# A change to a kernel

A Trainium2 kernel in raw Bass. Each change is traced through the code before it is run; then its result is given, and at the end why.

## The inputs

From the reference program:

~~~python
kernel_name = 'mk_recurrent_d2_jaxref_r4_d6d27f'
~~~

The reference program's inputs, by name, type and shape:

~~~text
L0_attn_x: float32 [4, 1024, 256]
L0_attn_proj_mat: float32 [16, 128]
L0_attn_wq: float32 [256, 256]
L0_attn_bq: float32 [256]
L0_attn_wk: float32 [256, 256]
L0_attn_bk: float32 [256]
L0_attn_wv: float32 [256, 256]
L0_attn_bv: float32 [256]
L0_attn_wo: float32 [256, 256]
L0_attn_bo: float32 [256]
L0_attn_ln1_g: float32 [256]
L0_attn_ln1_b: float32 [256]
L0_attn_w1: float32 [256, 1024]
L0_attn_b1: float32 [1024]
L0_attn_w2: float32 [1024, 256]
L0_attn_b2: float32 [256]
L0_attn_ln2_g: float32 [256]
L0_attn_ln2_b: float32 [256]
L0_ffn_W_r: float32 [256, 256]
L0_ffn_W_k: float32 [256, 256]
L0_ffn_W_v: float32 [256, 256]
L0_ffn_mu_r: float32 [256]
L0_ffn_mu_k: float32 [256]
L1_attn_W_in: float32 [1024, 256]
L1_attn_conv_w: float32 [512, 4]
L1_attn_conv_b: float32 [512]
L1_attn_W_xproj: float32 [48, 512]
L1_attn_W_dt: float32 [512, 16]
L1_attn_b_dt: float32 [512]
L1_attn_A_log: float32 [512, 16]
L1_attn_D_skip: float32 [512]
L1_attn_W_out: float32 [256, 512]
L1_ffn_gate_W: float32 [256, 8]
L1_ffn_gate_b: float32 [8]
L1_ffn_W1: float32 [8, 256, 512]
L1_ffn_b1: float32 [8, 512]
L1_ffn_W2: float32 [8, 512, 256]
L1_ffn_b2: float32 [8, 256]
L1_ffn_ln_gamma: float32 [256]
L1_ffn_ln_beta: float32 [256]
~~~

## The kernel

This version passes the check below. Parts that the changes do not touch are left out, as marked.

~~~python
import numpy as np
from contextlib import ExitStack
import concourse.bass as bass
from concourse import mybir
F32 = mybir.dt.float32
BF16 = mybir.dt.bfloat16
I32 = mybir.dt.int32
ALU = mybir.AluOpType
ACT = mybir.ActivationFunctionType
AX = mybir.AxisListType
B, L, D = 4, 1024, 256
P = 128
# ... lines 13 to 44 left out
def sequence():
    seq = [(0, j) for j in PRE]
    for b in range(B):
        seq += [(b, j) for j in body()]
        n = [(b + 1, j) for j in PRE] if b + 1 < B else []
        if not n:
            seq += [(b, ("mx", m)) for m in range(2 * KD)]
# ... lines 52 to 56 left out
def phase_a(nc, g):
# ... lines 58 to 63 left out
    with ctx:
        def sb(name, shape, dt=F32):
            return ctx.enter_context(nc.sbuf_tensor(name, shape, dt))
        def sem(name):
            return ctx.enter_context(nc.semaphore(name))
# ... lines 69 to 114 left out
        aw_in = sem("w_in"); id_in = sem("ident_in"); c_in = sem("cols_in"); a_in = sem("attention_w_in"); p_in = sem("p_in")
        vb_ok = sem("v_bias_ok"); xb_ok = sem("x_bias_ok"); sb_ok = sem("s_bias_ok")
        r_ok = sem("r_ok"); vv_ok = sem("vv_ok"); gl_ok = sem("gl_ok"); mx_ok = sem("mx_ok")
        proj_in = sem("proj_in"); proj_split = sem("proj_split"); prep = sem("prep")
        xin_in = sem("xin_in"); xres_in = sem("xres_in"); stored = sem("stored")
        full = [sem(f"full{i}") for i in range(3)]
        dve = sem("dve_chain")
        xn_ok = sem("xn_ok"); x2_ok = sem("x2_ok"); xh_ok = sem("xh_ok"); s1_ok = sem("s1_ok")
        tr_ok = sem("tr_ok"); hi_ok = sem("hi_ok"); r1_ok = sem("r1_ok"); mid_ok = sem("mid_ok"); lo_ok = sem("lo_ok")
        part_out = [sem(f"part_out{i}") for i in range(2)]; st_in = [sem(f"stack_in{i}") for i in range(2)]
        v_ok = sem("v_ok")
        turns_a = sem("turns_by_act"); turns_v = sem("turns_by_dve"); rr_ok = sem("rr_ok"); ra_ok = sem("ra_ok")
        feat_ok = sem("feat_ok"); feat_used = sem("feat_used")
        kv_ok = sem("kv_ok"); kvs_ok = sem("kvs_ok"); kv_turned = sem("kv_turned"); at_ok = sem("at_ok")
        h_ok = sem("h_ok"); mix_ok = sem("mix_ok"); part_ok = sem("mix_parts"); th_ok = sem("th_ok")
        kr_ok = sem("kr_ok"); kact_ok = sem("kact_ok"); out_ok = sem("out_ok"); g_ok = sem("g_ok")
        x1_ok = sem("x1_ok"); xnT_ok = sem("xnT_ok"); lg_ok = sem("lg_ok")
# ... lines 132 to 153 left out
        for m in range(2 * KD):
            READ["mx", m] = (mx_ok, 0, m + 1)
# ... lines 156 to 165 left out
        with nc.Block() as block:
            @block.sync
            def _(sp):
                def load(dst, src, s=aw_in):
                    sp.dma_start(dst, src).then_inc(s, 16)
# ... lines 171 to 204 left out
                def batch(b, last):
# ... lines 206 to 208 left out
                    if not last:
# ... lines 210 to 213 left out
                    if last:
# ... lines 215 to 219 left out
                    if not last:
# ... lines 221 to 226 left out
                    if not last:
# ... lines 228 to 241 left out
            def _(pool):
# ... lines 243 to 249 left out
                def add_bias(t, i, n, ok):
                    nc.gpsimd.tensor_tensor(t, t, bias[:, i:i + 1, :].to_broadcast([P, n, D]), ALU.add).then_inc(ok, 1)
# ... lines 252 to 263 left out
                def mixture(b, i):
                    dst = (xr, xk)[i]
                    for k in range(KD):
                        nc.gpsimd.tensor_scalar(dst[:, k, :], xnT[:, k, 0:L], omu[:, i, k:k + 1], None, ALU.mult).then_inc(part_ok, 1)
                        nc.gpsimd.tensor_scalar(aT[:, k, :], xnT[:, k, 1:L + 1], cols[:, 6 + i, k:k + 1], None, ALU.mult).then_inc(part_ok, 1)
                    for k in range(KD):
                        pool.wait_ge(part_ok, (b * 2 + i) * 2 * KD + 2 * k + 2)
                        nc.gpsimd.tensor_tensor(dst[:, k, :], dst[:, k, :], aT[:, k, :], ALU.add).then_inc(mix_ok, 1)
# ... lines 272 to 291 left out
            def layer_norm_stats(v_, link, src, ready=None):
# ... lines 293 to 302 left out
                v_.tensor_scalar(var, mv[:, :, 1], EPS, None, ALU.add).then_inc(dve, 1)
# ... lines 304 to 306 left out
                v_.tensor_scalar(y.bitcast(I32), h.bitcast(I32), -1.0, RSQRT_SEED, ALU.mult, ALU.add).then_inc(dve, 1)
                link(1)
                for _ in range(3):
# ... lines 310 to 313 left out
                    v_.scalar_tensor_tensor(y, y2, 1.5, y, ALU.add, ALU.mult).then_inc(dve, 1)
                    link(1)
            def normalise(v_, dst, src, ok):
                for t in range(TB):
                    v_.tensor_scalar(dst[:, t, :], src[:, t, :], mv[:, t, 0:1], rs[:, 1, t:t + 1],
                                     ALU.subtract, ALU.mult).then_inc(ok, 1)
            @block.vector
            def _(dv):
                v_ = nc.vector
                def prepare():
                    dv.wait_ge(c_in, 16 * 8)
                    v_.tensor_scalar(omu[:, :, :], cols[:, 6:8, :], -1.0, 1.0, ALU.mult, ALU.add).then_inc(proj_split, 1)
# ... lines 326 to 347 left out
                def remainder(b, q):
# ... lines 349 to 353 left out
                    v_.scalar_tensor_tensor(fc[:, q % 3, :], slot(b, name, m)[:, :], cols[:, "qk".index(name), m:m + 1], parts[:, q % 2, 0, :],
                                            ALU.add, ALU.subtract).then_inc(r1_ok, 1)
                def batch(b, last):
# ... lines 357 to 360 left out
                    def whole_turns(s):
# ... lines 362 to 365 left out
                        v_.tensor_scalar(fs[:, s % NF_, :], slot(b, *job)[:, :], ROUND, None, ALU.add).then_inc(turns_v, 1)
# ... lines 367 to 405 left out
                    def attended(t):
                        if t % 4 == 0:
                            i = t // 4
                            wait_full(dv, b, "wo", i)
                            v_.tensor_tensor(four(s1, i), slot(b, "wo", i)[:, :], four(xn, i), ALU.add).then_inc(s1_ok, 1)
# ... lines 411 to 415 left out
                    for i in range(2):
                        dv.wait_ge(vv_ok, b * 2 + i + 1)
                        v_.scalar_tensor_tensor(four(v, i), four(v, i), 1.0, xr[:, i, :], ALU.add, ALU.mult).then_inc(out_ok, 1)
                    if not last:
# ... lines 420 to 423 left out
                    for c in range(NC_):
                        wait_full(dv, b, "w2", c)
                        v_.tensor_tensor(four(s1, c), slot(b, "w2", c)[:, :], four(s1, c), ALU.add).then_inc(s1_ok, 1)
# ... lines 427 to 432 left out
                    v_.tensor_tensor(s1[:, :, :], s1[:, :, :], xres[:, :, :], ALU.add).then_inc(x1_ok, 1)
                    dv.wait_ge(x1_ok, b + 1)
                    if not last:
# ... lines 436 to 439 left out
                    if not last:
# ... lines 441 to 445 left out
                    assert n[0] == (DVE_LINKS if last else DVE_LINKS + 2 * LN_LINKS)
# ... lines 447 to 458 left out
            def _(ac):
                A = nc.scalar.activation
                four = lambda ap, i: ap[:, 4 * i:4 * i + 4, :].rearrange("p t d -> p (t d)")
                def copy_transposed(b, name, c, dst, ok, **scale):
                    wait_full(ac, b, name, c)
                    for k in range(KD):
                        i = A(dst(k), slot(b, name, c)[:, k * CH:(k + 1) * CH], ACT.Identity, **{n: f(k) for n, f in scale.items()})
# ... lines 466 to 510 left out
                def batch(b, last):
# ... lines 512 to 547 left out
                    if last:
                        for m in range(2 * KD):
                            wait_full(ac, b, "mx", m)
                            A(xi4[:, m, 3:3 + L], slot(b, "mx", m)[:, :], ACT.Identity).then_inc(mx_ok, 1)
# ... lines 552 to 559 left out
            def _(pe):
# ... lines 561 to 633 left out
                def batch(b, last):
# ... lines 635 to 738 left out
                    if last:
                        pe.wait_ge(g["m_in_ok"], 16)
                        pe.wait_ge(g["m_x_in"], 16)
                        for m in range(2 * KD):
                            by_channel(b, ("mx", m), w_in, xT)
# ... lines 744 to 752 left out
KI = DI // P
STEPS = KI * NS
NBB, NCB, NH, NU = 3, 4, 3, KI + 1
# ... lines 756 to 812 left out
GROUP = 3
# ... lines 814 to 816 left out
NR, NF, LAG, NX = 6, 9, 6, 8
FINISH = [[n - LAG] if n >= LAG - 1 else [] for n in range(NTILE)]
FINISH[NTILE - 2] = [NTILE - 8, NTILE - 7]
FINISH[NTILE - 1] = [NTILE - 6, NTILE - 5, NTILE - 4]
def phase_me(nc, g):
    AT = half_jobs()
    with ExitStack() as ctx:
        def sb(name, shape, dt=F32):
            return ctx.enter_context(nc.sbuf_tensor(name, shape, dt))
        def sem(name):
            return ctx.enter_context(nc.semaphore(name))
# ... lines 828 to 834 left out
            v = v if dt is F32 else v.bitcast(dt)
            if len(shape) == 2:
                return v.rearrange("p (a b) -> p a b", b=shape[1])
            if len(shape) == 3:
                return v.rearrange("p (a b c) -> p a b c", b=shape[1], c=shape[2])
            return v
        w_in = part(early, 0, [KD, 2 * DI])
        xT = part(early, 2 * L, [KD, L])
        tapd = part(early, 4 * L, [KI, DC, P])
        sig = part(early, 6 * L, [2, L])
        cb = part(rows, 0, [NCB, L])
        bb = part(rows, NCB * L, [NBB, L])
        soft = part(rows, 7 * L, [L])
        h = part(late, 0, [NH, L])
        pr = part(late, 3 * L, [NH, L])
        dB = part(late, 6 * L, [2, L])
        dt = part(late, 8 * L, [2, L])
        w_bc, w_dt, acol, taps, vecs, one, ident = (g[n] for n in ("w_bc", "w_dt", "acol", "taps", "vecs", "one", "ident_m"))
        w_out = sb("mw_out", [P, KI, D])
        dus = sb("dus", [P, L])
        xi = sb("m_xi", [P, 2, DC - 1 + L])
        zu = sb("m_zu", [P, NU, 2, L])
        zs, u = zu[:, :, 0, :], zu[:, :, 1, :]
        yT = sb("m_yT", [P, KI, L])
        bc = sb("m_bc", [2 * NS, L])
        dr = sb("m_dr", [2 * DR, L])
        so = sb("m_so", [P, TB, D])
        pos = sb("pos", [P, 2, NT], I32)
        ent = sb("ent", [P, 2, NT, 4], I32)
        texp = sb("texp", [P, 2, NTILE], I32)
        ext = sb("ext", [P, 2, NTILE, 4], I32)
        gamma = sb("gamma", [P, 2, D])
        b1c = sb("e_b1c", [P, E * HE // P])
        taken = [0]
        def table(shape, dt=F32):
            at = taken[0]
            taken[0] += int(np.prod(shape))
            assert taken[0] <= 8 * L
            return part(late, at, shape, dt)
        eidx_i = table([NT, E], I32); eidx = table([NT, E]); jidx_i = table([NTILE, E], I32); jidx = table([NTILE, E])
        keep = table([E, NT]); one8 = table([E]); m8 = table([NT]); ex = table([NT, E])
        srt = table([NT, 8]); srti = table([NT, 8], mybir.dt.uint32); idf = table([NT, 2])
        oh = table([NT, E]); tot = table([E, NT]); inc = table([E, NT]); a8 = table([NT, E]); cnt = table([4, E])
        jge = table([NTILE, E]); jf = table([NTILE]); posf = table([NT])
        tri = table([P]); ones = table([P]); ipad = table([NTILE, 4], I32)
        e_w1 = part(early, 0, [KD, E * HE])
        e_w2 = [xi[:, :, :].rearrange("p m t -> p (m t)")[:, 0:E * D]] + [zu[:, k, :, :].rearrange("p a t -> p (a t)") for k in (1, 2, 3)]
        b2 = zu[:, 4, :, :].rearrange("p a t -> p (a t)")
        f = part(rows, 0, [NF, D])
        mx = part(rows, NF * D, [NX, 2 * D])
        at_e = [0]
        def tile(shape):
            at = at_e[0]
            at_e[0] += int(np.prod(shape))
            assert at_e[0] <= 8 * L
            return part(late, at, shape)
        rest = tile([NR - 2, 2 * D]); out1 = tile([3, 2 * D])
        first = part(late, 8 * L, [2, 2 * D])
        row = lambda n: first[:, n % NR, :] if n % NR < 2 else rest[:, n % NR - 2, :]
        xsT = tile([2, KD * P]); ws = tile([2, KD * HE]); hT = tile([2, HE])
        st = sb("st_e", [P, 2, GROUP, 6]); mv = sb("mv_e", [P, 2, GROUP, 2]); rs = sb("rs_e", [P, 4, GROUP]); spare = sb("spare_e", [P, 1])
        Q = [ctx.enter_context(nc.psum_tensor(f"m_Q{i}", [P, 2, CH], F32)) for i in range(4)]
        pT1, pM2a, pM2b, pT2 = Q
        product = lambda q: (pM2a, pM2b)[q // 2 % 2][:, q % 2, 0:D]
        dA, du, _, Y = (q[:, :, :].rearrange("p a b -> p (a b)") for q in Q)
        X = [Q[2][:, i, :] for i in range(2)]
        R0, R1 = Q[3][:, 0, :], Q[3][:, 1, :]
        w_ok, in_ok, x_in = (g[n] for n in ("m_w_in", "m_in_ok", "m_x_in"))
        wo_in = sem("m_wo_in"); skip_ok = sem("m_skip_ok"); dus_ok = sem("m_dus_ok"); prep = sem("m_prep"); diag_ok = sem("m_diag"); a_ok = sem("m_a_ok")
        bc_st = sem("m_bc_stored"); stored = sem("m_stored")
        b_in = [sem(f"m_b_in{i}") for i in range(NBB)]
        c_in = [sem(f"m_c_in{i}") for i in range(NCB)]
        x_full = sem("m_x_full"); x_read = sem("m_x_read")
        sig_ok = sem("m_sig_ok"); silu_ok = sem("m_silu_ok"); soft_ok = sem("m_soft_ok"); dt_ok = sem("m_dt_ok"); du_ok = sem("m_du_ok")
        dA_ok = sem("m_dA_ok"); dB_ok = sem("m_dB_ok")
        h_ok = sem("m_h_ok"); pr_ok = sem("m_pr_ok"); y_full = sem("m_y_full"); yg_ok = sem("m_yg_ok")
        cst = sem("e_const"); rt = sem("e_route"); rt_pe = sem("e_route_pe"); rt_act = sem("e_route_act"); rt_ok = sem("e_route_ok")
        pads = sem("e_pads"); sc = sem("e_scattered"); ext_in = sem("e_ext_in");
        e_in = sem("e_small_in"); w1_in = sem("e_w1_in"); w2_in = sem("e_w2_in"); b2_in = sem("e_b2_in")
        r_in = [sem(f"e_row_in{i}") for i in range(NR)]; mx_in = [sem(f"e_mx_in{i}") for i in range(NX)]
# ... lines 915 to 921 stand in the diff
        turns_of = [len(range(i, NTILE, NR)) for i in range(NR)]
        one_hot_at = []
        with nc.Block() as block:
            @block.sync
            def _(sp):
                sp.dma_start(w_out[:, :, :], g["W_outT"].rearrange("(k p) n -> p k n", p=P)).then_inc(wo_in, 16)
                with nc.allow_non_contiguous_dma(reason="small weights, once"):
                    sp.dma_start(b1c[:, :], g["e_b1"].rearrange("e (k p) -> p (e k)", p=P)).then_inc(e_in, 16)
                for i, n in enumerate(("ln_gamma", "ln_beta")):
                    sp.dma_start(gamma[:, i, :], g[n].rearrange("(a n) -> a n", a=1).to_broadcast([P, D])).then_inc(e_in, 16)
                sp.wait_ge(pads, 1)
                with nc.allow_non_contiguous_dma(reason="16 bytes a row"):
                    for r in range(2):
                        sp.dma_start(g[f"ext{r}_s"].rearrange("(t p) w -> p t w", p=P), ipad).then_inc(pads, 16)
                def store_rows(b):
                    sp.wait_ge(x_read, AT[b, "bc", 0, 1] + 1)
                    sp.dma_start(g["bc_s"][b], bc[:, :]).then_inc(bc_st, 16)
                    sp.wait_ge(bc_st, 16 * (b + 1))
                def next_input(b):
                    sp.wait_ge(x_full, AT[b - 1, "z", 3, 1] + 1)
                    sp.dma_start(xT[:, :, :], g["xn1T_s"][b]).then_inc(x_in, 16)
                def store_out(b):
                    sp.wait_ge(x_read, AT[b, "out", 0, 3] + 1)
                    sp.dma_start(g["mx_s"][b * L:(b + 1) * L, 0:D].rearrange("(t p) d -> p t d", p=P), so[:, :, :]).then_inc(stored, 16)
                def rows_in(b, i):
                    n = b * STEPS + i
                    row = lambda j: g["bc_s"][b, j:j + 1, :].to_broadcast([P, L])
                    if n >= NBB:
                        sp.wait_ge(dB_ok, n - NBB + 1)
                    sp.dma_start(bb[:, n % NBB, :], row(i % NS)).then_inc(b_in[n % NBB], 16)
                    if n >= NCB:
                        sp.wait_ge(pr_ok, n - NCB + 1)
                    sp.dma_start(cb[:, n % NCB, :], row(NS + i % NS)).then_inc(c_in[n % NCB], 16)
                def expert_weights(i):
                    if i in LOAD_W1:
                        e = LOAD_W1.index(i)
                        if e == 0:
                            sp.wait_ge(silu_ok, B * NQT)
                        sp.dma_start(e_w1[:, :, e * HE:(e + 1) * HE], g["e_W1"][e].rearrange("(k p) n -> p k n", p=P)).then_inc(w1_in, 16)
                    if i in LOAD_W2:
                        k = LOAD_W2.index(i)
                        if k == 0:
                            sp.wait_ge(x_full, AT[B - 1, "conv", 3, 1] + 1)
                        else:
                            sp.wait_ge(yg_ok, (B - 1) * KI + k - 1)
                        sp.dma_start(e_w2[k].rearrange("p (e n) -> p e n", e=E), g["e_W2"][:, k * P:(k + 1) * P, :].rearrange("e p n -> p e n")).then_inc(w2_in, 16)
                    if i == LOAD_B2:
                        sp.wait_ge(yg_ok, B * KI - 1)
                        sp.dma_start(b2[:, :], g["e_b2"].rearrange("e n -> (e n)").rearrange("(a n) -> a n", a=1).to_broadcast([P, E * D])).then_inc(b2_in, 16)
                store_rows(0)
                for b in range(B):
                    for i in range(STEPS):
                        rows_in(b, i)
                        if i == (4 if b else 11) and b + 1 < B:
                            next_input(b + 1)
                        if i == 20 and b:
                            store_out(b - 1)
                        if i == 8 and b == B - 1:
                            sp.wait_ge(sc, 64 * 16)
                            with nc.allow_non_contiguous_dma(reason="16 bytes a row"):
                                for r in range(2):
                                    sp.dma_start(ext[:, r, :, :], g[f"ext{r}_s"].rearrange("(t p) w -> p t w", p=P)).then_inc(ext_in, 16)
                        if b == B - 1:
                            expert_weights(i)
                        if i == STEPS - 4 and b + 1 < B:
                            store_rows(b + 1)
                store_out(B - 1)
                for n in range(NTILE):
                    sp.wait_ge(row_ok, 2 * n + 2)
                    sp.dma_start(g["r1_s"][n * P:(n + 1) * P, :], out1[:, n % 3, :]).then_inc(r1_out[n % 3], 16)
                for i in range(NF):
                    sp.wait_ge(og_out[i], 16 * len(range(i, NTILE, NF)))
            @block.gpsimd
            def _(pool):
                nc.gpsimd.memset(xi4[:, :, 0:DC - 1], 0.0).then_inc(prep, 1)
                nc.gpsimd.memset(xi[:, :, 0:DC - 1], 0.0).then_inc(prep, 1)
                nc.gpsimd.memset(dr[:, :], 1.0).then_inc(prep, 1)
                nc.gpsimd.memset(ipad[:, :, :], 0).then_inc(cst, 1)
                pool.wait_ge(cst, 1)
                nc.gpsimd.iota(ipad[:, :, 2], pattern=[[P, NTILE]], base=B * L, channel_multiplier=1).then_inc(pads, 1)
# ... lines 1002 to 1013 left out
                def silu(b, kind, m):
                    q = tile_at(b, kind, m)
                    dst = (u if kind == "conv" else zs)[:, (b * KI + m) % NU, :]
                    pool.wait_ge(sig_ok, 3 * q + 3)
                    nc.gpsimd.tensor_tensor(dst, dst, sig[:, q % 2, :], ALU.mult).then_inc(silu_ok, 1)
                def rate(t):
                    pool.wait_ge(soft_ok, 2 * t + 2)
                    nc.gpsimd.tensor_tensor(dt[:, t % 2, :], dt[:, t % 2, :], soft[:, :], ALU.add).then_inc(dt_ok, 1)
# ... lines 1022 to 1028 left out
                    pool.wait_ge(c_in[n % NCB], 16 * (n // NCB) + 16)
                    if n >= NH:
                        pool.wait_ge(y_full, n - NH + 1)
                    pool.wait_ge(h_ok, n + 1)
                    nc.gpsimd.tensor_tensor(pr[:, n % NH, :], h[:, n % NH, :], cb[:, n % NCB, :], ALU.mult).then_inc(pr_ok, 1)
                def besides(b, m, s):
                    more = b + 1 < B
                    t = b * KI + m
                    if m == 0:
                        if s == 1 and b:
                            silu(b, "z", 3)
                        elif s == 8:
                            rate(t + 1)
                        elif not b and s in (6, 12, 15):
                            silu(0, "z", (6, 12, 15).index(s))
                    elif m == 1:
                        if s == 2 and not b:
                            silu(0, "z", 3)
                        elif s == 9:
                            rate(t + 1)
                        elif s == 11 and more:
                            silu(b + 1, "conv", 0)
                        elif s == 14 and more:
                            silu(b + 1, "z", 0)
                    elif m == 2:
                        if s == 1 and more:
                            silu(b + 1, "conv", 1)
                        elif s == 4 and more:
                            silu(b + 1, "z", 1)
                        elif s == 12:
                            rate(t + 1)
                        elif s == 14 and more:
                            silu(b + 1, "conv", 2)
                    elif more:
                        if s == 2:
                            silu(b + 1, "conv", 3)
                        elif s == 5:
                            silu(b + 1, "z", 2)
                        elif s == 12:
                            rate(t + 1)
                for m in range(KI):
                    silu(0, "conv", m)
                pool.wait_ge(rt_ok, 1)
                pool.wait_ge(pads, 33)
                def enter(i):
                    r, t = divmod(i, NT)
                    nc.gpsimd.indirect_dma_start(g[f"ext{r}_s"], bass.IndirectOffsetOnAxis(ap=pos[:, r, t:t + 1], axis=0),
                                                 ent[:, r, t, :], None).then_inc(sc, 16)
                def index(r, n, i):
                    return bass.IndirectOffsetOnAxis(ap=ext[:, r, n, i:i + 1], axis=0)
                def first_rows(n):
                    nc.gpsimd.indirect_dma_start(row(n)[:, 0:D], None, g["xn1_s"].rearrange("b n d -> (b n) d"), index(0, n, 0)).then_inc(r_in[n % NR], 16)
                for b in range(B):
                    for i in range(STEPS):
                        times_c(b, i)
                        if b in (1, 2) and i % 2:
                            enter(((b - 1) * STEPS + i) // 2)
                        besides(b, i // NS, i % NS)
                        t = b * KI + i // NS
                        if i % NS == DRIVE[i // NS] and t + 1 < B * KI:
                            drive(t + 1)
                        if b == B - 1 and i == STEPS - 8:
                            pool.wait_ge(ext_in, 32)
                            pool.wait_ge(dA_ok, (B * KI - 1) * NS)
                            first_rows(0)
                            first_rows(1)
                pool.wait_ge(yg_ok, B * KI)
                for n in range(2, NTILE):
                    if n >= NR:
                        pool.wait_ge(t1, n - NR + 1)
                        pool.wait_ge(row_ok, 2 * (n - NR) + 2)
                    first_rows(n)
                for i in range(3):
                    pool.wait_ge(r1_out[i], 16 * len(range(i, NTILE, 3)))
                pool.wait_ge(row_ok, 2 * NTILE)
                pool.wait_ge(stored, 16 * B)
                def second_rows(n):
                    if n >= NR:
                        pool.wait_ge(t1, NTILE + n - NR + 1)
                        pool.wait_ge(m2c, NTILE + n - NR + 1)
# ... lines 1109 to 1126 stand in the diff
                ac.wait_ge(w_ok, 16 * g["loads"])
                ac.wait_ge(prep, 3)
                nc.scalar.preload_act_table_set("natural_log_exp_and_others")
                A(acol[:, :, :], acol[:, :, :], ACT.Exp).then_inc(a_ok, 1)
                ac.wait_ge(a_ok, 2)
                def driven(t):
                    if t:
                        ac.wait_ge(dus_ok, t)
                    else:
                        ac.wait_ge(du_ok, 1)
                def evacuate(b, kind, m, c):
                    at = AT[b, kind, m, c]
                    t = b * KI + m
                    ac.wait_ge(x_full, at + 1)
                    src = X[at % 2]
                    if kind == "x":
                        if m >= 2 or b:
                            ac.wait_ge(x_full, AT[b - (m < 2), "conv", (m - 2) % KI, 1] + 1)
                        A(xi[:, m % 2, DC - 1 + c * CH:DC - 1 + (c + 1) * CH], src[:, :], ACT.Identity).then_inc(x_read, 1)
                    elif kind == "conv":
                        if t >= NU:
                            ac.wait_ge(skip_ok, t - NU + 1)
                            driven(t - NU)
                        A(half(u[:, t % NU, :], c), src[:, :], ACT.Identity, bias=vecs[:, 0, m:m + 1]).then_inc(x_read, 1)
                    elif kind == "z":
                        if t >= NU:
                            ac.wait_ge(yg_ok, t - NU + 1)
                        A(half(zs[:, t % NU, :], c), src[:, :], ACT.Identity).then_inc(x_read, 1)
                    elif kind == "bc":
                        if b:
                            ac.wait_ge(bc_st, 16 * b)
                        A(half(dr[0:DR, :], c), src[2 * NS:2 * NS + DR, :], ACT.Identity)
                        A(half(bc[:, :], c), src[0:2 * NS, :], ACT.Identity).then_inc(x_read, 1)
                    elif kind == "dt":
                        if t:
                            ac.wait_ge(dt_ok, t)
                        if t >= 2:
                            driven(t - 2)
                            ac.wait_ge(dA_ok, (t - 1) * NS)
                        A(half(dt[:, t % 2, :], c), src[:, :], ACT.Relu)
                        A(half(soft[:, :], c), src[:, :], ACT.Abs).then_inc(x_read, 1)
                    else:
                        if b:
                            ac.wait_ge(stored, 16 * b)
                        A(so[:, 2 * c:2 * c + 2, :].rearrange("p t d -> p (t d)"), src[:, :], ACT.Identity).then_inc(x_read, 1)
                def sigmoid(b, kind, m, link):
                    q = tile_at(b, kind, m)
                    t = b * KI + m
                    v = sig[:, q % 2, :]
                    if link == 0:
                        ac.wait_ge(x_read, AT[b, kind, m, 1] + 1)
                        if q >= 2:
                            ac.wait_ge(silu_ok, q - 1)
                        A(v, (u if kind == "conv" else zs)[:, t % NU, :], ACT.Exp, scale=-1.0).then_inc(sig_ok, 1)
                    elif link == 1:
                        ac.wait_ge(sig_ok, 3 * q + 1)
                        A(v, v, ACT.Ln, bias=one[:, :]).then_inc(sig_ok, 1)
                    else:
                        ac.wait_ge(sig_ok, 3 * q + 2)
                        A(v, v, ACT.Exp, scale=-1.0).then_inc(sig_ok, 1)
                def softplus(t, link):
                    if link == 0:
                        ac.wait_ge(x_read, AT[t // KI, "dt", t % KI, 1] + 1)
                        A(soft[:, :], soft[:, :], ACT.Exp, scale=-1.0).then_inc(soft_ok, 1)
                    else:
                        ac.wait_ge(soft_ok, 2 * t + 1)
                        A(soft[:, :], soft[:, :], ACT.Ln, bias=one[:, :]).then_inc(soft_ok, 1)
                def decay(b, i):
                    n = b * STEPS + i
                    m = i // NS
                    ac.wait_ge(dt_ok, b * KI + m + 1)
                    if n:
                        ac.wait_ge(h_ok, n)
                    A(dA[:, :], dt[:, (b * KI + m) % 2, :], ACT.Exp, scale=acol[:, m, i % NS:i % NS + 1]).then_inc(dA_ok, 1)
                def drive_out(t):
                    ac.wait_ge(dus_ok, t)
                    ac.wait_ge(dB_ok, t * NS)
                    A(du[:, :], dus[:, :], ACT.Identity).then_inc(du_ok, 1)
                def skip_term(t):
                    if t:
# ... lines 1207 to 1375 left out
                def silu(n):
                    ac.wait_ge(fn, n + 1)
                    A(f[:, n % NF, :], f[:, n % NF, :], ACT.Silu).then_inc(sl, 1)
# ... lines 1379 to 1393 left out
            def _(dv):
# ... lines 1395 to 1413 left out
                def route():
                    dv.wait_ge(rt_act, 1)
                    step(v_.tensor_reduce(m8, ex, AX.X, ALU.add))
# ... lines 1417 to 1430 left out
                    for r in range(2):
# ... lines 1432 to 1439 left out
                        step(v_.tensor_tensor_scan(flat(inc), flat(keep), flat(tot), 0.0, ALU.mult, ALU.add))
                        step(v_.tensor_tensor(tot, inc, tot, ALU.subtract))
                        step(v_.tensor_scalar(cnt[:, 0, :], inc[:, :, NT - 1], 1.0 / P, (P / 2 - 0.5) / P, ALU.mult, ALU.add))
                        step(v_.tensor_scalar(cnt[:, 0, :], cnt[:, 0, :], ROUND, ROUND, ALU.add, ALU.subtract))
                        step(v_.tensor_tensor_scan(cnt[:, 1, :], one8, cnt[:, 0, :], 0.0, ALU.mult, ALU.add))
                        step(v_.tensor_tensor(cnt[:, 2, :], cnt[:, 1, :], cnt[:, 0, :], ALU.subtract))
                        step(v_.tensor_scalar(cnt[:, 2, :], cnt[:, 2, :], float(P), None, ALU.mult))
                        step(v_.tensor_tensor(a8, R0[:, 0:NT * E].rearrange("p (t e) -> p t e", e=E), tot.rearrange("p e t -> p t e"), ALU.add))
                        step(v_.tensor_tensor(a8, a8, over_t(cnt[:, 2, :], NT), ALU.add))
                        step(v_.tensor_tensor(a8, a8, oh, ALU.mult))
                        step(v_.tensor_reduce(posf, a8, AX.X, ALU.add))
                        step(v_.tensor_copy(pos[:, r, :], posf))
                        step(v_.tensor_tensor(jge, jidx, over_t(cnt[:, 1, :], NTILE), ALU.is_ge))
                        step(v_.tensor_reduce(jf, jge, AX.X, ALU.add))
                        step(v_.tensor_scalar(jf, jf, float(E - 1), None, ALU.min))
                        step(v_.tensor_copy(texp[:, r, :], jf))
                    v_.memset(rs[:, 0, 0:1], 0.0).then_inc(rt_ok, 1)
                def times_b(n):
                    t = n // NS
                    dv.wait_ge(b_in[n % NBB], 16 * (n // NBB) + 16)
                    dv.wait_ge(du_ok, t + 1)
                    if n >= 2:
                        dv.wait_ge(h_ok, n - 1)
                    v_.tensor_tensor(dB[:, n % 2, :], du[:, :], bb[:, n % NBB, :], ALU.mult).then_inc(dB_ok, 1)
                def scan(n):
                    dv.wait_ge(dA_ok, n + 1)
                    dv.wait_ge(dB_ok, n + 1)
                    if n >= NH:
                        dv.wait_ge(pr_ok, n - NH + 1)
                    v_.tensor_tensor_scan(h[:, n % NH, :], dA[:, :], dB[:, n % 2, :], 0.0, ALU.mult, ALU.add).then_inc(h_ok, 1)
                def gate(t):
                    dv.wait_ge(y_full, (t + 1) * NS)
                    dv.wait_ge(silu_ok, tile_at(t // KI, "z", t % KI) + 1)
                    if t >= KI:
                        dv.wait_ge(x_full, AT[t // KI - 1, "out", 0, 3] + 1)
                    v_.tensor_tensor(yT[:, t % KI, :], zs[:, t % NU, :], Y[:, :], ALU.mult).then_inc(yg_ok, 1)
                route()
                dv.wait_ge(soft_ok, 2)
                v_.tensor_tensor(dt[:, 0, :], dt[:, 0, :], soft[:, :], ALU.add).then_inc(dt_ok, 1)
                dv.wait_ge(dt_ok, 1)
                dv.wait_ge(silu_ok, tile_at(0, "conv", 0) + 1)
                v_.tensor_tensor(du[:, :], dt[:, 0, :], u[:, 0, :], ALU.mult).then_inc(du_ok, 1)
                times_b(0)
                for n in range(B * STEPS):
                    scan(n)
                    if n + 1 < B * STEPS:
                        times_b(n + 1)
                    if n >= NS and n % NS == 1:
                        gate(n // NS - 1)
                gate(B * KI - 1)
                dv.wait_ge(x_read, AT[B - 1, "part", 0, 3] + 1)
                for c in range(4):
                    at = AT[B - 1, "out", 0, c]
                    dv.wait_ge(x_full, at + 1)
                    v = so[:, 2 * c:2 * c + 2, :].rearrange("p t d -> p (t d)")
                    v_.tensor_tensor(v, X[at % 2], v, ALU.add).then_inc(x_read, 1)
                def boost(n):
                    dv.wait_ge(m2, n + 1)
                    if n >= 3:
                        dv.wait_ge(r1_out[n % 3], 16 * (n // 3))
                    w = ext[:, 0, n, 3:4].bitcast(F32)
                    if n == 0:
                        dv.wait_ge(b2_in, 16)
                    e = dv.value_load(texp[0:1, 0, n:n + 1], min_val=0, max_val=E - 1)
                    m = out1[:, n % 3, D:]
                    v_.tensor_tensor(m, product(n), b2[:, bass.ds(e * D, D)], ALU.add).then_inc(m2c, 1)
                    dv.wait_ge(m2c, n + 1)
                    v_.scalar_tensor_tensor(out1[:, n % 3, 0:D], m, 0.5, row(n)[:, 0:D], ALU.mult, ALU.add).then_inc(row_ok, 1)
                    v_.scalar_tensor_tensor(m, m, w, row(n)[:, 0:D], ALU.mult, ALU.add).then_inc(row_ok, 1)
                c = [0]
                def link(ins):
                    ins.then_inc(ln, 1)
                    c[0] += 1
                    dv.wait_ge(ln, c[0])
                def fuse(n):
                    if n >= NF:
                        dv.wait_ge(og_out[n % NF], 16 * (n // NF))
                    w = ext[:, 1, n, 3:4].bitcast(F32)
                    e = dv.value_load(texp[0:1, 1, n:n + 1], min_val=0, max_val=E - 1)
                    dv.wait_ge(r_in[n % NR], 16 * (turns_of[n % NR] + n // NR + 1))
                    link(v_.scalar_tensor_tensor(row(n)[:, D:], b2[:, bass.ds(e * D, D)], w, row(n)[:, D:], ALU.mult, ALU.add))
                    dv.wait_ge(m2, NTILE + n + 1)
                    dst = f[:, n % NF, :]
                    v_.scalar_tensor_tensor(dst, product(NTILE + n), w, row(n)[:, D:], ALU.mult, ALU.add).then_inc(m2c, 1)
                    dv.wait_ge(m2c, NTILE + n + 1)
                    link(v_.bn_stats(st[:, n // 3 % 2, n % 3, :], dst))
                    link(v_.bn_aggr(mv[:, n // 3 % 2, n % 3, :], st[:, n // 3 % 2, n % 3, :]))
                def normalise(q):
                    var, y, y2 = (rs[:, i, :] for i in range(3))
# ... lines 1529 to 1535 stand in the diff
                    for i in range(GROUP):
                        dst = f[:, (q * GROUP + i) % NF, :]
                        v_.scalar_tensor_tensor(dst, dst, mv[:, q % 2, i, 0:1], gamma[:, 0, :], ALU.subtract, ALU.mult).then_inc(ln, 1)
                    c[0] += GROUP
                    dv.wait_ge(ln, c[0])
                    for i in range(GROUP):
                        dst = f[:, (q * GROUP + i) % NF, :]
                        v_.scalar_tensor_tensor(dst, dst, y[:, i:i + 1], gamma[:, 1, :], ALU.mult, ALU.add).then_inc(fn, 1)
                def finish(n):
                    dv.wait_ge(sl, n + 1)
# ... lines 1546 to 1553 stand in the diff
                    fuse(n)
                    for i in FINISH[n]:
                        if i >= 0:
                            finish(i)
                    if n % GROUP == GROUP - 1:
                        normalise(n // GROUP)
                for n in range(NTILE - GROUP, NTILE):
                    finish(n)
            @block.tensor
            def _(pe):
                mm = nc.tensor.matmul
                pe.wait_ge(w_ok, 16 * g["loads"])
                pe.wait_ge(in_ok, 16)
                done = [0]
                def half_job(b, kind, m, c, piece=0):
                    at = AT[b, kind, m, c]
                    dst = X[at % 2]
                    if piece == 0 and at >= 2:
                        pe.wait_ge(x_read, at - 1)
                    if kind in ("x", "z"):
                        pe.wait_ge(x_in, b * 16 + 16)
                        for k in range(KD):
                            ins = mm(dst[:, :], w_in[:, k, (m + KI * (kind == "z")) * P:(m + KI * (kind == "z") + 1) * P],
                                     half(xT[:, k, :], c), start=(k == 0), stop=(k == KD - 1))
                    elif kind == "conv":
                        src = xi[:, m % 2, :] if b else xi4[:, m, :]
                        if b:
                            pe.wait_ge(x_read, AT[b, "x", m, c] + 1)
                        else:
                            pe.wait_ge(prep, 1)
                            pe.wait_ge(diag_ok, (m + 1) * DC)
                        for k in range(2 * piece, 2 * piece + 2):
                            ins = mm(dst[:, :], tapd[:, m, k, :], src[:, c * CH + k:c * CH + k + CH],
                                     start=(k == 0), stop=(k == DC - 1), skip_group_check=True)
                    elif kind == "bc":
                        pe.wait_ge(silu_ok, tile_at(b, "conv", 3) + 1)
                        for k in range(2 * piece, 2 * piece + 2):
                            ins = mm(dst[0:2 * NS + DR, :], w_bc[:, k, :], half(u[:, (b * KI + k) % NU, :], c),
                                     start=(k == 0), stop=(k == KI - 1), skip_group_check=True)
                    elif kind == "dt":
                        pe.wait_ge(x_read, AT[b, "bc", 0, c] + 1)
                        ins = mm(dst[:, :], w_dt[:, m * P:(m + 1) * P], half(dr[0:DR + 1, :], c), start=True, stop=True)
                    else:
                        some = range(KI - 1) if kind == "part" else (KI - 1,) if b == B - 1 else range(KI)
                        pe.wait_ge(yg_ok, b * KI + some[-1] + 1)
                        if b == 0:
                            pe.wait_ge(wo_in, 16)
                        for k in some:
                            ins = mm(dst[:, piece * D:(piece + 1) * D], yT[:, k, (2 * c + piece) * P:(2 * c + piece + 1) * P], w_out[:, k, :],
                                     start=(k == some[0]), stop=(k == some[-1]), skip_group_check=True)
                    if piece == PIECES[kind] - 1:
                        assert at == done[0]
                        done[0] += 1
                        ins.then_inc(x_full, 1)
                def first_rows():
                    for k in range(KI):
                        pe.wait_ge(silu_ok, tile_at(0, "conv", k) + 1)
                        for c in range(NC_):
                            at = AT[0, "bc", 0, c]
                            if k == 0:
                                pe.wait_ge(x_read, at - 1)
                            ins = mm(X[at % 2][0:2 * NS + DR, :], w_bc[:, k, :], half(u[:, k, :], c),
                                     start=(k == 0), stop=(k == KI - 1), skip_group_check=True)
                            if k == KI - 1:
                                assert at == done[0]
                                done[0] += 1
                                ins.then_inc(x_full, 1)
                def add_state(n):
                    pe.wait_ge(pr_ok, n + 1)
                    if n % NS == 0:
                        pe.wait_ge(skip_ok, n // NS + 1)
                    for c in range(NC_):
                        ins = mm(half(Y, c), ident[:, :], half(pr[:, n % NH, :], c),
                                 start=False, stop=(n % NS == NS - 1), skip_group_check=True)
                    ins.then_inc(y_full, 1)
                def count(r):
                    pe.wait_ge(cst, 13)
                    pe.wait_ge(rt, one_hot_at[r])
                    twice = oh.rearrange("p t e -> p (t e)").unsqueeze(1).to_broadcast([P, 2, NT * E])
                    mm(R0.rearrange("p (a n) -> p a n", a=2), tri[:, :], twice, start=True, stop=True).then_inc(rt_pe, 1)
# ... lines 1634 to 1706 left out
def scan_weights(nc, g, sp):
    matrix = lambda ap: ap.rearrange("(k p) n -> p k n", p=P)
    with nc.allow_non_contiguous_dma(reason="small weights, once"):
# ... lines 1710 to 1714 left out
        for dst, src in pairs:
            sp.dma_start(dst, src).then_inc(g["m_w_in"], 16)
# ... lines 1717 to 1758 left out
~~~

## The check

Each version is built for the chip and then run in the instruction-level simulator with its race detector on. The run must end, and the outputs must be finite and agree with the reference within bounds. A version can fail by a data race, a semaphore race, a deadlock, NaN or inf, wrong values, a read of memory that it has not written, or a refusal by the build. The simulator fills memory that was never written with NaN and refuses most reads of bytes that still belong to an earlier tile.

## Change 1, to the kernel above

~~~diff
--- before.py
+++ after.py
@@ -915,7 +915,7 @@
         t1 = sem("e_t1"); t1c = sem("e_t1c"); picked = sem("e_picked")
         t2 = sem("e_t2"); t2c = sem("e_t2c"); m2 = sem("e_m2"); m2c = sem("e_m2c")
         row_ok = sem("e_row_ok"); r1_out = [sem(f"e_r1_out{i}") for i in range(3)]
-        ln = sem("e_ln"); fn = sem("e_fn"); sl = sem("e_silu"); fin = sem("e_fin"); og_out = [sem(f"e_og_out{i}") for i in range(NF)]; f_out = sem("e_out")
+        ln = sem("e_ln"); fn = sem("e_fn"); sl = sem("e_silu"); fin = sem("e_fin"); last = sem("e_last"); og_out = [sem(f"e_og_out{i}") for i in range(NF)]; f_out = sem("e_out")
         def tile_at(b, kind, m):
             return b * NQT + (TILES if b else TILES0).index((kind, m))
         half = lambda ap, c: ap[:, c * CH:(c + 1) * CH]
@@ -1109,18 +1109,20 @@
                     nc.gpsimd.indirect_dma_start(row(n), None, g["r1_s"], index(1, n, 0)).then_inc(r_in[n % NR], 16)
                 def last_rows(n):
                     if n >= NX:
-                        pool.wait_ge(fin, 2 * (n - NX) + 2)
+                        pool.wait_ge(last, n - NX + 1)
                     nc.gpsimd.indirect_dma_start(mx[:, n % NX, :], None, g["mx_s"], index(1, n, 1)).then_inc(mx_in[n % NX], 16)
                 def finished(n):
-                    pool.wait_ge(fin, 2 * n + 2)
+                    pool.wait_ge(fin, n + 1)
+                    nc.gpsimd.tensor_tensor(f[:, n % NF, :], f[:, n % NF, :], mx[:, n % NX, D:], ALU.add).then_inc(last, 1)
+                    pool.wait_ge(last, n + 1)
                     nc.gpsimd.indirect_dma_start(g["out"].rearrange("b n d -> (b n) d"), index(1, n, 2), f[:, n % NF, :], None, bounds_check=B * L - 1, oob_is_err=False).then_inc(og_out[n % NF], 16)
                 for n in range(NTILE + 2 * LAG):
                     if n < NTILE:
                         second_rows(n)
+                    if n >= 2 * LAG:
+                        finished(n - 2 * LAG)
                     if 0 <= n - LAG + 2 < NTILE:
                         last_rows(n - LAG + 2)
-                    if n >= 2 * LAG:
-                        finished(n - 2 * LAG)
             @block.scalar
             def _(ac):
                 A = nc.scalar.activation
@@ -1529,7 +1531,7 @@
                     link(v_.tensor_scalar(var, mv[:, q % 2, :, 1], EPS, None, ALU.add))
                     link(v_.tensor_scalar(y2.bitcast(I32), var.bitcast(I32), 1, None, ALU.logical_shift_right))
                     link(v_.tensor_scalar(y.bitcast(I32), y2.bitcast(I32), -1.0, RSQRT_SEED, ALU.mult, ALU.add))
-                    for _ in range(4):
+                    for _ in range(3):
                         link(v_.tensor_tensor(y2, y, y, ALU.mult))
                         link(v_.scalar_tensor_tensor(y2, y2, -0.5, var, ALU.mult, ALU.mult))
                         link(v_.scalar_tensor_tensor(y, y2, 1.5, y, ALU.add, ALU.mult))
@@ -1546,8 +1548,6 @@
                     dv.wait_ge(mx_in[n % NX], 16 * (n // NX) + 16)
                     dst = f[:, n % NF, :]
                     v_.tensor_tensor(dst, dst, mx[:, n % NX, 0:D], ALU.mult).then_inc(fin, 1)
-                    dv.wait_ge(fin, 2 * n + 1)
-                    v_.tensor_tensor(dst, dst, mx[:, n % NX, D:], ALU.add).then_inc(fin, 1)
                 for n in range(NTILE):
                     boost(n)
                 for n in range(NTILE):
~~~

### Trace

1. Hunks in order.
 - Hunk 1 adds one semaphore, `last`.
 - Hunk 2a: `last_rows` waits `last >= n-NX+1` instead of `fin >= 2*(n-NX)+2`.
 - Hunk 2b: `finished` waits `fin >= n+1`, adds `mx[:, n % NX, D:]` into `f[:, n % NF, :]` on GpSimd, waits `last`, then stores.
 - Hunk 2c: the Pool loop runs `finished` before `last_rows`.
 - Hunk 3: Newton trips in `normalise` go from 4 to 3.
 - Hunk 4: `finish` on DVE loses its own `fin` wait and its add, so `fin` rises by 1 per tile.

2. Semaphore supply. The printed `sem(...)` lines of `phase_me`, with r_in 6, mx_in 8, og_out 9, b_in 3, c_in 4 and r1_out 3, come to about 80 including `last`, plus a few from `g`. The core has 256, of which some are reserved, and there is room.

3. Can `last_rows` wait on something issued later on its own queue? With NX = 8 and LAG = 6, `last_rows(k)` runs at trip k+4 and needs `last >= k-7`, the add of tile k-8. `finished(k-8)` runs at trip k-8+12 = k+4, the same trip. At trip 12, `finished(0)` raises `last` to 1, then `last_rows(8)` waits for 1. Under the old order the wait would precede its only source; `if n >= 2 * LAG: finished(...)` now stands first.

4. Does `finished` then block a load that DVE needs to reach that `fin`? At trip n, Pool waits `fin >= n-11`, from `finish(n-12)`, which DVE runs after `fuse(n-6)`. That fuse needs row n-6, issued at trip n-6. `finish(n-12)` needs `mx_in` of tile n-12, issued at trip n-8, and `sl`, whose normalise group ended by `fuse(n-10)`. All are issued earlier.

5. The other cycle edge: `fuse(n)` for n >= 9 waits `og_out[n % NF]` for the store of tile n-9, issued at Pool trip n+3. That trip first waits in `second_rows(n+3)` for `m2c` of tile n-3, then for `fin` from `finish(n-9)`, which follows `fuse(n-3)`. Both precede `fuse(n)`. Middle trip n = 20: store 11 is at trip 23, needing tile 17 fused and `finish(11)` after `fuse(17)`.

6. Tail. `FINISH[NTILE-2]` holds NTILE-8 and NTILE-7; `FINISH[NTILE-1]` holds NTILE-6 to NTILE-4; the closing loop takes three. The last `last_rows(NTILE-1)` needs tile NTILE-9 finished, which follows `fuse(NTILE-3)`. `finish(NTILE-4)` needs its mx load, at trip NTILE, after `finished(NTILE-12)`, whose finish follows `fuse(NTILE-6)`. `fuse(NTILE-1)` needs store NTILE-10, whose finish follows `fuse(NTILE-4)`. The loop reaches `finished(NTILE-1)`; no cycle appears.

7. Is f racing? DVE's multiply increments `fin`; Pool's add waits `fin >= n+1`. Only multiplies now increment it, in tile order, so the count names the tile. The store reads f only after `pool.wait_ge(last, n + 1)`, which matters because the Trainium skill says consecutive Pool instructions are no barrier between Q7 cores. `fuse(n+9)` overwrites the slot after `og_out` is full, hence after the add.

8. Is mx racing? Pool's new read of `mx[..., D:]` has no direct wait on `mx_in`, but DVE waits `mx_in[n % NX]` to its full 16*(n//8)+16 before the multiply that raises `fin`, so the order is transitive. Refill of the slot waits `last >= n-7`: the add of tile n-8 has completed, and it followed that tile's multiply through `fin`. Increments of `mx_in` also stay after DVE's wait.

9. Removed DVE wait `fin >= 2*n+1`: it guarded only the removed add. Neighbouring finishes use different f slots.

10. Operand legality: f and mx are float32 SBUF views of [P, 256] over all partitions; GpSimd may add them, and no PSUM is touched. Rows D: come from the same full-width `mx_s` gather as before.

11. Do three Newton trips suffice? A bit-trick seed off by about 3.4% gives errors near 1.8e-3, 5e-6, then fp32 rounding. `layer_norm_stats` already uses three. `link` counts `c[0]` dynamically, so `ln` waits follow the shorter loop. Lines 1207 to 1375 and 1379 to 1393 are left out; no printed line elsewhere waits on `fin`.

12. Weighing: no fault found. The riskiest new access is Pool's in-place add on f and mx, closed by `pool.wait_ge(fin, n + 1)` and `pool.wait_ge(last, n + 1)`, with the reorder closing the self-deadlock. The forecast is a pass.

Verdict before the run: it passes the check (chance of passing: 92 in 100).

### Result

The version passed the check. It also gave the right result on a Trainium2 chip.

## Why change 1 passed

A near version deadlocked:

~~~text
DeadlockException: Deadlock detected!
simulate(): machine quiescent with 5 timeline(s) still parked — deadlock:
  Core 0: PL waits for an instruction of its own.
  Core 0: PL is stuck at I-9305 (RegisterMove, just before kernel.py:1113): e_last (Sem229) is 0 and must be >= 1. PL I-9308 (TensorTensor, kernel.py:1116) would add 1, but comes 2 instructions after this wait, on the same engine; 38 more instructions would add to it.
  Core 0: SP is stuck at I-7641 (EventSemaphore, just after kernel.py:991): e_og_out0 (Sem230) is 0 and must be >= 80. PL I-9312 (DMACopy, kernel.py:1118) would add 16, but comes 4 instructions after I-9305, where PL is stuck; 4 more instructions would add to it.
[cut]
~~~

From that version to this one:

~~~diff
--- before.py
+++ after.py
@@ -1120,8 +1120,8 @@
                     if n < NTILE:
                         second_rows(n)
+                    if n >= 2 * LAG:
+                        finished(n - 2 * LAG)
                     if 0 <= n - LAG + 2 < NTILE:
                         last_rows(n - LAG + 2)
-                    if n >= 2 * LAG:
-                        finished(n - 2 * LAG)
             @block.scalar
             def _(ac):
~~~

The riskiest place is the Pool queue's own wait. Before the change `last_rows` waited on `fin`, which DVE incremented. Now it waits `last >= n - NX + 1`, and `last` is incremented only by the GpSimd add inside `finished`, on the queue that waits.

Tile k is loaded by `last_rows(k)` at trip k+4, and the add of tile k-8 also falls at trip (k-8)+12 = k+4. The pass therefore rests on order within the trip: `if n >= 2 * LAG: finished(n - 2 * LAG)` now precedes the `last_rows` call. At trip 12 `finished(0)` raises `last` to 1, then `last_rows(8)` needs 1.

The near version differs only in that order. Its message says "PL waits for an instruction of its own": `e_last` is 0 and must be at least 1, and the TensorTensor I-9308 that would add it comes later on the same engine. The 38 further increments make 39 tiles. SP's wait for 80 on `e_og_out0` follows from the stuck Pool queue.

The rule comes from the code and the message. The moved add is ordered by `pool.wait_ge(fin, n + 1)` before it and `pool.wait_ge(last, n + 1)` after it; DVE's `mx_in` wait precedes its `fin` increment.

The trace in hindsight. The forecast was right. Step 3 decided it: it found that both calls fall in trip k+4 and that the old order would put the wait before its only source, exactly what the near run shows. The counts in steps 4 to 6 recount correctly. 

Step 2's "a few from `g`" was a guess, since left-out lines may create more semaphores; the message numbers `e_last` as Sem229, and the build accepted the kernel. Step 11 estimated that three Newton trips suffice; the check and the chip run both gave right values. The transitive order on `mx` in step 8 raised no race.

To carry over. When a wait is moved from a semaphore another engine increments to one the waiting queue increments itself, find the loop trip of the wait and of its increment; if they share a trip, the order of the calls in the body decides between progress and deadlock.
